# A change to a kernel

A Trainium2 kernel in raw Bass. Each change is traced through the code before it is run; then its result is given, and at the end why.

## The inputs

From the reference program:

~~~python
kernel_name = 'mk_adaln_attn_ffn_d1_seqx_r8_8cbaf1'
~~~

The reference program's inputs, by name, type and shape:

~~~text
x: float32 [128, 32, 256]
itok_B_0_7: int32 [128]
itok_B_1_198: int32 [128]
L0_cond_weights: float32 [8, 32, 32]
L0_attn_wq: float32 [256, 256]
L0_attn_wk: float32 [256, 256]
L0_attn_wv: float32 [256, 256]
L0_attn_wp: float32 [256, 256]
L0_cond2_weights: float32 [200, 32, 32]
L0_ffn_router_w: float32 [256, 16]
L0_ffn_gate_w: float32 [16, 256, 96]
L0_ffn_up_w: float32 [16, 256, 96]
L0_ffn_down_w: float32 [16, 96, 256]
~~~

## The kernel

This version passes the check below. Parts that the changes do not touch are left out, as marked.

~~~python
import concourse.bass as bass
from concourse import mybir
from contextlib import ExitStack
P = 128
BATCH, SEQ, D = 128, 32, 256
TOKENS = BATCH * SEQ
TILES = TOKENS // P
TG = 4
GROUPS = TILES // TG
GT = TG * P
BT = P // SEQ
KC = D // P
H, HD = 16, 16
HC = P // HD
VW = HD + 1
SLOTS = 4
E, F, TOPK = 16, 96, 2
ROW = D + 2
PITCH = TOKENS + P
EXPERT_TILES = (TOKENS * TOPK + E * (P - 1)) // P + 1
LAG = 3
DEEP = 8
TF, FIN = 2, 4
PADS = 16
EPS = 1e-5
MAGIC = 1.5 * 2.0 ** 23
QMAX = 127.0
NEG = -1e37
C_MIN = 1e-25
Y_ROWS = TOKENS * TOPK
# ... lines 31 to 34 left out
ALU = mybir.AluOpType
ACT = mybir.ActivationFunctionType
AX = mybir.AxisListType
def build(nc, x, sub, cond, w_mix1, wq, wk, wv, wp, w_mix2, w_router, w_gate, w_up, w_down, out):
    with ExitStack() as ctx:
        build_in(ctx, nc, x, sub, cond, w_mix1, wq, wk, wv, wp, w_mix2, w_router, w_gate, w_up, w_down, out)
def build_in(ctx, nc, x, sub, cond, w_mix1, wq, wk, wv, wp, w_mix2, w_router, w_gate, w_up, w_down, out):
    def sb(name, shape, dt=fp32):
        return ctx.enter_context(nc.sbuf_tensor(name, shape, dt))
    def sem(name):
        return ctx.enter_context(nc.semaphore(name))
    mix_d = [nc.dram_tensor(f"mix{i}_d", [BATCH, SEQ * SEQ], fp32, kind="Internal").ap() for i in range(2)]
    v_d = nc.dram_tensor("v_d", [GT, H * VW], fp32, kind="Internal").ap()
    routed = nc.dram_tensor("routed", [E * PITCH, ROW], fp32, kind="Internal").ap()
    y_d = nc.dram_tensor("y_d", [Y_ROWS, D], fp32, kind="Internal").ap()
    X = sb("X", [P, TILES, D])
    arena = sb("arena", [P, 2 * KC * HC * GT])
    KX_WORDS = KC * HC * GT
# ... lines 53 to 73 left out
    before = sb("before", [P, P], bf16)
# ... lines 75 to 103 left out
    sc = [sb(f"sc{i}", [P, H, SEQ]) for i in range(2)]
    mx = [sb(f"mx{i}", [P, H]) for i in range(2)]
# ... lines 106 to 118 left out
    both = sb("both", [P, TG, E], bf16)
# ... lines 120 to 127 left out
    GU_WORDS, DW_WORDS, PAD_WORDS = KC * E * 2 * F, E * D, PADS * ROW
    gu = arena[:, 0:GU_WORDS].rearrange("p (c e f) -> p c e f", c=KC, e=E)
    dw = arena[0:F, GU_WORDS:GU_WORDS + DW_WORDS].rearrange("p (e d) -> p e d", e=E)
    PAD_AT = GU_WORDS + DW_WORDS
    pad = arena[:, PAD_AT:PAD_AT + PAD_WORDS].rearrange("p (k r) -> p k r", r=ROW)
    FIN_WORDS = TF * TOPK * D
# ... lines 134 to 156 left out
    bank = [ctx.enter_context(nc.psum_tensor(f"bank{i}", [P, 512], fp32)) for i in range(8)]
    ps_a, ps_q, ps_k, ps_pt, ps_o, ps_c = bank[0], bank[1], bank[2], bank[5], bank[6], bank[7]
    ps_s = [bank[3], bank[4]]
    ps_h = [ps_c, ps_a]
    ids_in, w_in, rw_in = sem("ids_in"), sem("w_in"), sem("rw_in")
    mix_got, mix_put, mix_in = [[sem(f"{n}{i}") for i in range(m)] for n, m in (("mix_got", 2), ("mix_put", 3), ("mix_in", 3))]
    x_in = [sem("x_in0"), sem("x_in1")]
    const_ok, mixz_ok, zero0_ok, zero1_ok = sem("const_ok"), sem("mixz_ok"), sem("zero0_ok"), sem("zero1_ok")
    wabs_ok, am_sum, am_ok, wT_ps, wT_ok = [sem(n) for n in ("wabs_ok", "am_sum", "am_ok", "wT_ps", "wT_ok")]
    bd1_ok, bd2_ok, causal_ok = sem("bd1_ok"), sem("bd2_ok"), sem("causal_ok")
    y_ready, var_ok, rstd_ok, centred, s1_ok, z1_ok, z2_ok, q1_ok, q2_ok = [sem(n) for n in ("y_ready", "var_ok", "rstd_ok", "centred", "s1_ok", "z1_ok", "z2_ok", "q1_ok", "q2_ok")]
    diag_ok, xqT_ready, xqT_copied, srow_ready, srow_copied = [sem(n) for n in ("diag_ok", "xqT_ready", "xqT_copied", "srow_ready", "srow_copied")]
    q_ready, q_copied, k_ready, k_scaled, v_ready, v_copied = [sem(n) for n in ("q_ready", "q_copied", "k_ready", "k_scaled", "v_ready", "v_copied")]
    kx_in, v_put, vx_in = sem("kx_in"), sem("v_put"), sem("vx_in")
    sc_ready, sub_ok, exp_ok = [sem(n) for n in ("sc_ready", "sub_ok", "exp_ok")]
    pT_ready, pT_copied, o_ready, o_ok = [sem(n) for n in ("pT_ready", "pT_copied", "o_ready", "o_ok")]
    oqT_ready, oqT_copied, proj_ready, x1_ok, h_ready, h_copied = [sem(n) for n in ("oqT_ready", "oqT_copied", "proj_ready", "x1_ok", "h_ready", "h_copied")]
    hT_ready, hT_copied, scT_ready, scT_copied, rt_ready, rsub_ok, rexp_ok, both_ok, rank_ready, rank_used, pos_ok, scattered = [
        sem(n) for n in ("hT_ready", "hT_copied", "scT_ready", "scT_copied", "rt_ready", "rsub_ok", "rexp_ok", "both_ok", "rank_ready", "rank_used", "pos_ok", "scattered")]
    gu_in, dw_in, pad_ok, padi_ok, padded, first_row_ok, expert_ok = [
        sem(n) for n in ("gu_in", "dw_in", "pad_ok", "padi_ok", "padded", "first_row_ok", "expert_ok")]
    xe_in = [sem(f"xe_in{i}") for i in range(DEEP)]
    y_put = [sem(f"y_put{i}") for i in range(DEEP)]
    xeT_ready, xeT_copied, gu_ready, silu_ok, hh_ok, hhT_ready, hhT_copied, ye_ready, ye_copied = [
        sem(n) for n in ("xeT_ready", "xeT_copied", "gu_ready", "silu_ok", "hh_ok", "hhT_ready", "hhT_copied", "ye_ready", "ye_copied")]
    fin_in = [sem(f"fin_in{i}") for i in range(FIN)]
    passed = sem("passed")
    pair_ok, fin_ok, out_put = sem("pair_ok"), sem("fin_ok"), sem("out_put")
    def wait(eng, s, g, per_group, nth, lag=0):
        if isinstance(g, int) and g < lag:
            return
        eng.wait_ge(s, (g - lag) * per_group + nth)
    def pipeline(eng, iteration, without_a, without_b):
        iteration(0, 0, None, None, None, 0)
        iteration(1, 1, 0, None, None, 1)
        iteration(2, 2, 1, 0, None, 0)
        iteration(3, 3, 2, 1, 0, 1)
        with eng.Fori(2, GROUPS // 2) as i:
            iteration(2 * i, 2 * i, 2 * i - 1, 2 * i - 2, 2 * i - 3, 0)
            iteration(2 * i + 1, 2 * i + 1, 2 * i, 2 * i - 1, 2 * i - 2, 1)
        without_a(GROUPS, None, GROUPS - 1, GROUPS - 2, GROUPS - 3, 0)
        without_b(GROUPS + 1, None, None, GROUPS - 1, GROUPS - 2, 1)
        without_b(GROUPS + 2, None, None, None, GROUPS - 1, 0)
    def both_of(a, c):
        if a is None and c is None:
            return None
        return slice(0 if a is not None else 1, 2 if c is not None else 1)
    def stand(eng):
        eng.sem_inc(passed, 1)
    def since(eng, s, k, ago, first=1):
        if isinstance(k, int) and k < ago:
            return
        eng.wait_ge(s, k - ago + first)
    def tiles(eng, step, begin=None):
        for i in range(2):
            got = begin(i) if begin else None
            for j in range(DEEP):
                step(DEEP * i + j, j, i, got)
        with eng.Fori(2, EXPERT_TILES // DEEP) as i:
            got = begin(i) if begin else None
            for j in range(DEEP):
                step(DEEP * i + j, j, i, got)
        got = begin(EXPERT_TILES // DEEP) if begin else None
        for k in range(EXPERT_TILES, EXPERT_TILES + LAG):
            step(k, k % DEEP, k // DEEP, got)
    def put_before(eng, j, i, ago):
        turn = i - 1 if j < ago else i
        if not (isinstance(turn, int) and turn < 1):
            eng.wait_ge(y_put[(j - ago) % DEEP], 16 * turn)
    def registers(eng, name, n, i):
        turn = i if isinstance(i, int) else "n"
        return [eng.alloc_register(f"{name}{m}_{turn}") for m in range(n)]
    def parts(eng, step):
        for j in range(FIN):
            step(j, j, 0)
        with eng.Fori(1, TILES // (TF * FIN)) as i:
            for j in range(FIN):
                step(FIN * i + j, j, i)
# ... lines 235 to 239 left out
    with nc.Block() as block:
        @block.sync
        def _(sp):
            sp.dma_start(ids[:, 0:1], sub.unsqueeze(1)).then_inc(ids_in, 16)
            sp.dma_start(ids[:, 1:2], cond.unsqueeze(1)).then_inc(ids_in, 16)
            for i, w in enumerate((wq, wk, wv, wp)):
                sp.dma_start(w_nat[:, i], w.rearrange("(o p) d -> p o d", p=P)).then_inc(w_in, 16)
            def load_x(g):
                sp.dma_start(X[:, g * TG:(g + 1) * TG, :], x_v[:, g * TG:(g + 1) * TG, :]).then_inc(x_in[g % 2], 16)
            def regroup(i, t0, t1, part):
                put = mix_d[i][t0 * BT:t1 * BT, :]
                sp.dma_start(put, mix_rows[i][t0 * BT:t1 * BT, :]).then_inc(mix_put[part], 16)
                if part < 2:
                    load_x(part)
                sp.wait_ge(mix_put[part], 16)
                sp.dma_start(mix[i][:, t0:t1, :], put.rearrange("b (c d) -> (b c) d", d=SEQ).rearrange("(t p) d -> p t d", p=P)).then_inc(mix_in[part], 16)
            sp.wait_ge(mix_got[0], 16)
            sp.wait_ge(mixz_ok, 1)
# ... lines 258 to 262 left out
            def spread_k(g, par):
                if g is None:
                    return
                wait(sp, k_scaled, g, 2, 2)
                wait(sp, sc_ready, g, TG, TG, lag=2)
                if isinstance(g, int) and g < 2:
                    sp.wait_ge((zero0_ok, zero1_ok)[g], 1)
                for h in range(HC):
                    rows = slice(h * HD, (h + 1) * HD)
                    sp.dma_start(kx[par][rows, :, h, :], kT[rows, :, :]).then_inc(kx_in, 16)
            def spread_v(g):
                if g is None:
                    return
                wait(sp, v_copied, g, 2, 2)
                wait(sp, vx_in, g, 16 * SLOTS, 16 * SLOTS, lag=1)
                sp.dma_start(v_rows, v_sb[:, :, :, :].rearrange("p t h r -> p t (h r)")).then_inc(v_put, 16)
                wait(sp, v_put, g, 16, 16)
                wait(sp, o_ready, g, TG, TG, lag=1)
                for s in range(SLOTS):
                    sp.dma_start(vx[s * SEQ:(s + 1) * SEQ, :, s, :], v_slots[s]).then_inc(vx_in, 16)
            def iteration(it, a, b, c, d, par):
                spread_k(a, par)
                spread_v(a)
# ... lines 286 to 288 left out
            pipeline(sp, iteration, iteration, iteration)
            sp.wait_ge(sc_ready, TILES - TG)
            E_PIECE = E // 2
            pieces = [(half_, c, e) for half_ in range(2) for c in range(KC) for e in range(0, E, E_PIECE)]
            for n, (half_, c, e) in enumerate(pieces):
                if n:
                    sp.wait_ge(gu_in, 16 * n)
                sp.dma_start(gu[:, c, e:e + E_PIECE, half_ * F:(half_ + 1) * F],
                             (w_gate, w_up)[half_][e:e + E_PIECE, c * P:(c + 1) * P, :].rearrange("e p f -> p e f")).then_inc(gu_in, 16)
            sp.wait_ge(sc_ready, TILES)
            for n in range(2):
                if n:
# ... lines 301 to 303 left out
            def first_rows(i):
                if isinstance(i, int) and i >= EXPERT_TILES // DEEP:
                    return None
                rows = registers(sp, "row", DEEP, i)
                sp.load(rows, first_row[0:1, bass.ds(DEEP * i, DEEP)])
                if isinstance(i, int) and i == 0:
                    sp.wait_ge(scattered, 16 * TOPK * TILES)
                    sp.wait_ge(padded, 16)
                return [sp.snap(r, donate=True, min_val=0, max_val=E * PITCH - P) for r in rows]
            def load_rows(k, j, i, row):
                if isinstance(k, int) and k >= EXPERT_TILES:
                    return
                since(sp, hh_ok, k, DEEP)
                sp.dma_start(xe[j], routed[bass.ds(row[j], P), :]).then_inc(xe_in[j], 16)
# ... lines 318 to 320 left out
            def load_pair(q, j, i):
                wait(sp, fin_ok, q, 1, 1, lag=FIN)
                sp.dma_start(fin[j], y_v[:, bass.ds(q * TF, TF), :, :]).then_inc(fin_in[j], 16)
# ... lines 324 to 326 left out
        def _(pool):
# ... lines 328 to 348 left out
            g_.tensor_copy(ident_b[:, :], ident[:, :]).then_inc(const_ok, 1)
            pool.wait_ge(ids_in, 32)
            for i, table in enumerate((w_mix1, w_mix2)):
                g_.indirect_dma_start(mix_rows[i], None, table.rearrange("s c d -> s (c d)"),
# ... lines 353 to 355 left out
            g_.memset(vx[:, :, :, :], 0.0)
            pool.wait_ge(mix_in[0], 16)
            def spread(dst, i, g):
                src = mix[i][:, bass.ds(g * TG, TG), :].unsqueeze(2).to_broadcast([P, TG, BT, SEQ])
                return g_.tensor_tensor(dst[:, :, :, :], src, own[:, :].unsqueeze(1).unsqueeze(3).to_broadcast([P, TG, BT, SEQ]), ALU.mult)
            def spread1(g, par):
                if g is not None:
                    wait(pool, y_ready, g, 2, 2, lag=2)
                    spread(bd1[par], 0, g).then_inc(bd1_ok, 1)
            def spread2(g, par):
                if g is not None:
                    if isinstance(g, int) and g == 0:
                        pool.wait_ge(mix_in[2], 16)
                    wait(pool, h_ready, g, 2, 2, lag=2)
                    spread(bd2[par], 1, g).then_inc(bd2_ok, 1)
            spread1(0, 0)
            g_.memset(kx[0][:, :, :, :], 0.0).then_inc(zero0_ok, 1)
            def rstd_(it, which):
                if which is not None:
                    wait(pool, var_ok, it, 1, 1)
                    g_.tensor_tensor(rstd[:, which, :], veps[:, which, :], half[:, which, :], ALU.pow).then_inc(rstd_ok, 1)
            def diag_(g):
                if g is not None:
                    wait(pool, s1_ok, g, 1, 1)
                    wait(pool, srow_ready, g, 1, 1, lag=1)
                    g_.tensor_tensor(diag[:, :, :], ident[:, :].unsqueeze(1).to_broadcast([P, TG, P]),
                                     s1[:, :].unsqueeze(2).to_broadcast([P, TG, P]), ALU.mult).then_inc(diag_ok, 1)
            def scatter(g, t):
                if g is not None:
                    if t == 0:
                        wait(pool, pos_ok, g, 1, 1)
                        wait(pool, h_copied, g, 2, 2)
                        stand(pool)
                    for k in range(TOPK):
                        g_.indirect_dma_start(routed, bass.IndirectOffsetOnAxis(ap=posi[:, t, k:k + 1], axis=0),
                                              hrow[:, t, k, :], None).then_inc(scattered, 16)
            def last_zeros(it):
                if isinstance(it, int) and it == 0:
                    pool.wait_ge(wT_ps, 1)
                    for part in range(3):
                        pool.wait_ge(mix_put[part], 16)
                    g_.memset(kx[1][:, :, :, :], 0.0).then_inc(zero1_ok, 1)
            def zero_pad(it):
                if isinstance(it, int) and it == GROUPS + 2:
                    pool.wait_ge(sc_ready, TILES)
                    g_.memset(pad[:, :, :], 0.0).then_inc(pad_ok, 1)
            def put_pad(it):
                if isinstance(it, int) and it == GROUPS + 2:
                    pool.wait_ge(padi_ok, 1)
                    g_.indirect_dma_start(routed, bass.IndirectOffsetOnAxis(ap=pad_i[:, 0:1], axis=0), pad.rearrange("p k r -> p (k r)"), None).then_inc(padded, 16)
            def next_spread1(a, par):
                if a is not None:
                    if isinstance(a, int) and a == 0:
                        pool.wait_ge(mix_in[1], 16)
                    spread1(a + 1, 1 - par)
            def iteration(it, a, b, c, d, par):
                spread2(c, par)
                scatter(d, 0)
                rstd_(it, both_of(a, c))
                zero_pad(it)
                scatter(d, 1)
                diag_(a)
                next_spread1(a, par)
                put_pad(it)
                scatter(d, 2)
                scatter(d, 3)
                last_zeros(it)
            def without_a(it, a, b, c, d, par):
                scatter(d, 0)
                rstd_(it, both_of(a, c))
                scatter(d, 1)
                spread2(c, par)
                scatter(d, 2)
                scatter(d, 3)
            def without_b(it, a, b, c, d, par):
                zero_pad(it)
                scatter(d, 0)
                rstd_(it, both_of(a, c))
                put_pad(it)
                scatter(d, 1)
                scatter(d, 2)
                spread2(c, par)
                scatter(d, 3)
            pipeline(pool, iteration, without_a, without_b)
            def put_rows(k, j, i, _):
                if isinstance(k, int) and k < 3:
                    return
                since(pool, ye_copied, k, 3)
                stand(pool)
                n = (j - 3) % DEEP
                g_.indirect_dma_start(y_d, bass.IndirectOffsetOnAxis(ap=di[:, n:n + 1], axis=0), ye[n], None,
                                      bounds_check=Y_ROWS - 1, oob_is_err=False).then_inc(y_put[n], 16)
            tiles(pool, put_rows)
            def add_pair(q, j, i):
                pool.wait_ge(fin_in[j], 16 * i + 16)
                g_.tensor_tensor(fin[j][:, :, 0, :], fin[j][:, :, 0, :], fin[j][:, :, 1, :], ALU.add).then_inc(pair_ok, 1)
            parts(pool, add_pair)
        @block.scalar
        def _(act):
            a_ = nc.scalar
            act.wait_ge(wT_ps, 1)
            for i in range(2):
                a_.activation(wT[:, 2 * i:2 * i + 2, :, :], ps_s[i][:, :].bitcast(bf16).rearrange("p (w c o) -> p w c o", w=2, c=KC), ACT.Copy).then_inc(wT_ok, 1)
            def centre(it, a):
                if a is None:
                    return
                wait(act, var_ok, it, 1, 1)
                wait(act, z1_ok, a, 1, 1, lag=1)
                for t in range(TG):
                    last = a_.activation(cen[:, 0, t, :], (ps_q, ps_k)[t // 2][:, (t % 2) * D:(t % 2 + 1) * D], ACT.Identity, bias=nmean[:, 0, t:t + 1])
                last.then_inc(centred, 1)
            def whole(g, n, z_ok, read, done):
                if g is None:
                    return
                wait(act, z_ok, g, 1, 1)
                wait(act, read, g, 1, 1, lag=1)
                a_.activation(qn[:, n, :, :], cen[:, n, :, :], ACT.Copy, bias=-MAGIC).then_inc(done, 1)
            def copy_T(g, ready, dst, src, free, per, done):
                if g is None:
                    return
                wait(act, ready, g, 1, 1)
                wait(act, free, g, per, per, lag=1)
                a_.activation(dst[:, :, :], src[:, :].bitcast(bf16).rearrange("p (c t) -> p c t", c=KC), ACT.Copy).then_inc(done, 1)
            def copy_srow(g):
                if g is None:
                    return
                wait(act, srow_ready, g, 1, 1)
                wait(act, k_scaled, g, 2, 2, lag=1)
                a_.activation(s_row[:, :], ps_a[:, :], ACT.Copy).then_inc(srow_copied, 1)
            def copy_q(g, par, cc):
                if g is None:
                    return
                wait(act, q_ready, g, 2, cc + 1)
                wait(act, sc_ready, g, TG, TG, lag=2)
                a_.activation(qT[par][:, cc, :], ps_q[:, :], ACT.Copy).then_inc(q_copied, 1)
            def copy_v(g, n):
                if g is None:
                    return
                wait(act, v_ready, g, 2, n + 1)
                wait(act, s1_ok, g, 1, 1)
                wait(act, v_put, g, 16, 16, lag=1)
                src = (ps_q, ps_k)[n]
                for k in range(2):
                    t = 2 * n + k
                    last = a_.activation(v_sb[:, t, :, 0:HD], src[:, k * D:(k + 1) * D].rearrange("p (h r) -> p h r", h=H), ACT.Copy, scale=s_v[:, t:t + 1])
                last.then_inc(v_copied, 1)
            def exp_(g, par, t):
                if g is None:
                    return
                wait(act, sub_ok, g, TG, t + 1)
                if t >= 2:
                    wait(act, pT_ready, g, TG, t - 1)
                else:
                    wait(act, pT_ready, g, TG, TG + t - 1, lag=1)
                a_.activation(pr[t % 2][:, :, :, :].rearrange("p c s j -> p s c j"),
                              sc[t % 2][:, :, :].rearrange("p (s c) j -> p s c j", c=SLOTS), ACT.Exp, scale=s_qk[par][:, t:t + 1]).then_inc(exp_ok, 1)
            def copy_pT(g, t):
                if g is None:
                    return
                wait(act, pT_ready, g, TG, t + 1)
                if t >= 2:
                    wait(act, o_ready, g, TG, t - 1)
                else:
                    wait(act, o_ready, g, TG, TG + t - 1, lag=1)
                a_.activation(pT[t % 2][:, :, :], ps_pt[:, :].rearrange("p (c i) -> p c i", c=SLOTS), ACT.Copy).then_inc(pT_copied, 1)
            def copy_h(g, n):
                if g is None:
                    return
                wait(act, h_ready, g, 2, n + 1)
                wait(act, scattered, g, 16 * TG * TOPK, 16 * TG * TOPK, lag=1)
                for k in range(TOPK):
                    last = a_.activation(hrow[:, 2 * n:2 * n + 2, k, 0:D], ps_h[n][:, :].rearrange("p (t d) -> p t d", t=2), ACT.Copy)
                last.then_inc(h_copied, 1)
            def copy_hT(g, n):
                if g is None:
                    return
                wait(act, hT_ready, g, 2, n + 1)
                wait(act, scT_ready, g, 1, 1, lag=1)
                a_.activation(hT[:, :, 2 * n * P:(2 * n + 2) * P], ps_h[n][:, :].rearrange("p (c t) -> p c t", c=KC), ACT.Copy).then_inc(hT_copied, 1)
            def copy_scT(g):
                if g is None:
                    return
                wait(act, scT_ready, g, 1, 1)
                wait(act, rt_ready, g, 1, 1, lag=1)
                a_.activation(scT[:, :], ps_c[0:E, :], ACT.Copy).then_inc(scT_copied, 1)
            def exp_router(g):
                if g is None:
                    return
                wait(act, rsub_ok, g, 1, 1)
                a_.activation(rexp[:, :, :], rsub[:, :, :], ACT.Exp).then_inc(rexp_ok, 1)
            def iteration(it, a, b, c, d, par):
                centre(it, a)
                exp_(b, 1 - par, 0)
                copy_pT(b, 0)
                whole(a, 0, z1_ok, xqT_ready, q1_ok)
                whole(c, 1, z2_ok, oqT_ready, q2_ok)
                copy_T(a, xqT_ready, xq, ps_a, v_ready, 2, xqT_copied)
                copy_T(c, oqT_ready, oq, ps_c, proj_ready, 2, oqT_copied)
                exp_(b, 1 - par, 1)
                copy_srow(a)
                copy_pT(b, 1)
                exp_(b, 1 - par, 2)
                copy_q(a, par, 0)
                copy_h(c, 0)
                copy_h(c, 1)
                copy_pT(b, 2)
                copy_hT(c, 0)
                exp_(b, 1 - par, 3)
                copy_hT(c, 1)
                copy_scT(c)
                copy_q(a, par, 1)
                copy_pT(b, 3)
                exp_router(c)
                copy_v(a, 0)
                copy_v(a, 1)
            def without_a(it, a, b, c, d, par):
                exp_(b, 1 - par, 0)
                whole(c, 1, z2_ok, oqT_ready, q2_ok)
                copy_T(c, oqT_ready, oq, ps_c, proj_ready, 2, oqT_copied)
                copy_pT(b, 0)
                exp_(b, 1 - par, 1)
                exp_(b, 1 - par, 2)
                copy_pT(b, 1)
                copy_h(c, 0)
                copy_h(c, 1)
                copy_pT(b, 2)
                copy_hT(c, 0)
                copy_hT(c, 1)
                exp_(b, 1 - par, 3)
                copy_scT(c)
                copy_pT(b, 3)
                exp_router(c)
            def without_b(it, a, b, c, d, par):
                whole(c, 1, z2_ok, oqT_ready, q2_ok)
                copy_T(c, oqT_ready, oq, ps_c, proj_ready, 2, oqT_copied)
                copy_h(c, 0)
                copy_h(c, 1)
                copy_hT(c, 0)
                copy_hT(c, 1)
                copy_scT(c)
                exp_router(c)
# ... lines 597 to 599 left out
            def step(k, j, i, _):
                if not (isinstance(k, int) and k >= EXPERT_TILES):
                    since(act, xeT_ready, k, 0)
                    since(act, gu_ready, k, 2)
                    a_.activation(xeT[j % 2], bank[j % 2][:, 0:D].rearrange("p (c t) -> p c t", c=KC), ACT.Copy).then_inc(xeT_copied, 1)
                if not (isinstance(k, int) and not 1 <= k <= EXPERT_TILES):
                    n = (j + 1) % 2
                    since(act, gu_ready, k, 1)
                    since(act, hh_ok, k, 3)
                    a_.activation(sg[n], bank[2 + n][:, 0:F], ACT.Silu).then_inc(silu_ok, 1)
                if not (isinstance(k, int) and k < 3):
                    n = (j - 3) % DEEP
                    since(act, ye_ready, k, 3)
                    put_before(act, j, i, 3)
                    a_.activation(ye[n], bank[6 + n % 2][:, 0:D], ACT.Copy).then_inc(ye_copied, 1)
            tiles(act, step)
            def put_out(q, j, i):
                wait(act, fin_ok, q, 1, 1)
                act.dma_start(out_v[:, bass.ds(q * TF, TF), :], X[:, bass.ds(q * TF, TF), :]).then_inc(out_put, 16)
            parts(act, put_out)
        @block.vector
        def _(dve):
            v = nc.vector
            dve.wait_ge(w_in, 64)
            v.tensor_reduce(wabs[:, :], w_nat[:, :, :, :], AX.XY, ALU.add, apply_absolute_value=True).then_inc(wabs_ok, 1)
            dve.wait_ge(am_sum, 1)
            v.tensor_scalar(am[:, :], bank[0][:, 0:4], 1.0 / (D * D), None, ALU.mult)
# ... lines 627 to 635 left out
            dve.drain()
            v.tensor_scalar(w_q[:, :, :, :], w_z[:, :, :, :], -1.0, None, ALU.max).then_inc(am_ok, 1)
            dve.wait_ge(const_ok, 1)
            v.tensor_tensor(seen[:, :, :], seen[:, :, :], own[:, :].unsqueeze(2).to_broadcast([P, BT, SEQ]), ALU.mult)
            dve.drain()
            v.tensor_reduce(causal[:, :], seen[:, :, :].rearrange("p b j -> p j b"), AX.X, ALU.add)
            dve.drain()
            v.tensor_scalar(causal_b[:, :], causal[:, :], 1.0, -NEG, ALU.subtract, ALU.mult).then_inc(causal_ok, 1)
            def stats1(g, n):
                if g is None:
                    return
                wait(dve, y_ready, g, 2, n + 1)
                for t in (2 * n, 2 * n + 1):
                    v.bn_stats(stats[:, 0, t, :], (ps_q, ps_k)[n][:, (t % 2) * D:(t % 2 + 1) * D])
            def moments(it, a, c):
                which = both_of(a, c)
                if which is None:
                    return
                dve.drain()
                for n in range(which.start, which.stop):
                    for t in range(TG):
                        v.bn_aggr(mv[:, n, t, :], stats[:, n, t, :])
                dve.drain()
                v.tensor_scalar(nmean[:, which, :], mv[:, which, :, 0], -1.0, None, ALU.mult)
                v.tensor_scalar(veps[:, which, :], mv[:, which, :, 1], EPS, None, ALU.add).then_inc(var_ok, 1)
                if c is not None:
                    for t in range(TG):
                        v.tensor_scalar(cen[:, 1, t, :], cen[:, 1, t, :], mv[:, 1, t, 0:1], None, ALU.subtract)
            def quantise(it, a, c, par):
                which = both_of(a, c)
                if which is None:
                    return
                if a is not None:
                    wait(dve, centred, a, 1, 1)
                    wait(dve, diag_ok, a, 1, 1, lag=1)
                    wait(dve, v_copied, a, 2, 2, lag=1)
                    wait(dve, exp_ok, a, TG, TG, lag=2)
                    stand(dve)
                dve.drain()
                v.tensor_reduce(amax[:, which, :], cen[:, which, :, :], AX.X, ALU.max, apply_absolute_value=True)
                wait(dve, rstd_ok, it, 1, 1)
                stand(dve)
                dve.drain()
                v.tensor_tensor(amax[:, which, :], amax[:, which, :], rstd[:, which, :], ALU.mult)
                dve.drain()
                v.tensor_scalar(step_of[:, which, :], amax[:, which, :], 1e-5, 1.0 / QMAX, ALU.max, ALU.mult)
                dve.drain()
                v.reciprocal(inv[:, which, :], step_of[:, which, :])
                if c is not None:
                    v.tensor_scalar(s_p[:, :], step_of[:, 1, :], am[:, 3:4], None, ALU.mult)
                if a is not None:
                    v.tensor_scalar(s_qk[par][:, :], s1, c_qk[:, 0:1], HD ** -0.5, ALU.mult, ALU.mult)
                    v.tensor_scalar(s_v[:, :], s1, am[:, 2:3], None, ALU.mult).then_inc(s1_ok, 1)
                dve.drain()
                v.tensor_tensor(mul[:, which, :], inv[:, which, :], rstd[:, which, :], ALU.mult)
                dve.drain()
                for n in range(which.start, which.stop):
                    for t in range(TG):
                        last = v.tensor_scalar(cen[:, n, t, :], cen[:, n, t, :], mul[:, n, t:t + 1], MAGIC, ALU.mult, ALU.add)
                    last.then_inc((z1_ok, z2_ok)[n], 1)
            def scale_k(g, cc):
                if g is None:
                    return
                wait(dve, k_ready, g, 2, cc + 1)
                wait(dve, srow_copied, g, 1, 1)
                wait(dve, kx_in, g, 16 * HC, 16 * HC, lag=1)
                v.tensor_tensor(kT[:, cc, :], ps_k[:, :], s_row[:, :], ALU.mult).then_inc(k_scaled, 1)
            def sub_max(g, t):
                if g is None:
                    return
                wait(dve, sc_ready, g, TG, t + 1)
                if t >= 2:
                    wait(dve, exp_ok, g, TG, t - 1)
                else:
                    wait(dve, exp_ok, g, TG, TG + t - 1, lag=1)
                s = ps_s[t % 2][:, :].rearrange("p (h j) -> p h j", j=SEQ)
                v.tensor_reduce(mx[t % 2][:, :], s, AX.X, ALU.max)
                dve.drain()
                v.tensor_tensor(sc[t % 2][:, :, :], s, mx[t % 2][:, :].unsqueeze(2).to_broadcast([P, H, SEQ]), ALU.subtract).then_inc(sub_ok, 1)
            def norm_o(g, t):
                if g is None:
                    return
                wait(dve, o_ready, g, TG, t + 1)
                if t == 0:
                    wait(dve, q2_ok, g, 1, 1, lag=1)
                    if not (isinstance(g, int) and g < 1):
                        stand(dve)
                o = ps_o[:, 0:H * VW].rearrange("p (h r) -> p h r", r=VW)
                v.reciprocal(rs[:, :], o[:, :, HD])
                dve.drain()
                v.tensor_tensor(o_sb[:, t, :].rearrange("p (h r) -> p h r", r=HD), o[:, :, 0:HD], rs[:, :].unsqueeze(2).to_broadcast([P, H, HD]),
                                ALU.mult).then_inc(o_ok, 1)
                dve.drain()
                v.bn_stats(stats[:, 1, t, :], o_sb[:, t, :])
            def residual(g, n):
                if g is None:
                    return
                wait(dve, proj_ready, g, 2, n + 1)
                for k in range(2):
                    t = 2 * n + k
                    xt = X[:, bass.ds(g * TG + t, 1), :].rearrange("p o d -> p (o d)")
                    last = v.scalar_tensor_tensor(out=xt, in0=ps_h[n][:, k * D:(k + 1) * D], scalar=s_p[:, t:t + 1], in1=xt, op0=ALU.mult, op1=ALU.add)
                last.then_inc(x1_ok, 1)
            def route(g):
                if g is None:
                    return
                wait(dve, rt_ready, g, 1, 1)
                logits = ps_c[:, 0:TG * E].rearrange("p (t e) -> p t e", e=E)
                v.tensor_reduce(rmax[:, :], logits, AX.X, ALU.max)
                dve.drain()
                v.tensor_tensor(rsub[:, :, :], logits, rmax[:, :].unsqueeze(2).to_broadcast([P, TG, E]), ALU.subtract).then_inc(rsub_ok, 1)
            def choose(g):
                if g is None:
# ... lines 749 to 768 left out
            def place(g):
                if g is None:
                    return
                wait(dve, rank_ready, g, 1, 1)
                v.tensor_tensor(pos[:, :, :], ps_a[:, 0:TG * E].rearrange("p (t e) -> p t e", e=E),
                                filled[:, :].unsqueeze(1).to_broadcast([P, TG, E]), ALU.add)
                dve.drain()
                v.tensor_tensor(filled[:, :], filled[:, :], ps_a[:, TG * E:(TG + 1) * E], ALU.add).then_inc(rank_used, 1)
                v.tensor_tensor(posh[:, :, :, :], hot[:, :, :, :], pos[:, :, :].unsqueeze(2).to_broadcast([P, TG, TOPK, E]), ALU.mult)
                dve.drain()
                v.tensor_reduce(posf[:, :, :], posh[:, :, :, :], AX.X, ALU.add)
                dve.drain()
                v.tensor_copy(posi[:, :, :], posf[:, :, :]).then_inc(pos_ok, 1)
            def iteration(it, a, b, c, d, par):
                place(d)
                stats1(a, 0)
                stats1(a, 1)
                moments(it, a, c)
                sub_max(b, 0)
                quantise(it, a, c, par)
                sub_max(b, 1)
                sub_max(b, 2)
                residual(c, 0)
                residual(c, 1)
                norm_o(b, 0)
                sub_max(b, 3)
                scale_k(a, 0)
                norm_o(b, 1)
                scale_k(a, 1)
                norm_o(b, 2)
                route(c)
                choose(c)
                norm_o(b, 3)
            def without_a(it, a, b, c, d, par):
                place(d)
                moments(it, a, c)
                sub_max(b, 0)
                quantise(it, a, c, par)
                sub_max(b, 1)
                sub_max(b, 2)
                residual(c, 0)
                residual(c, 1)
                norm_o(b, 0)
                sub_max(b, 3)
                norm_o(b, 1)
                norm_o(b, 2)
                route(c)
                choose(c)
                norm_o(b, 3)
            def without_b(it, a, b, c, d, par):
                place(d)
                moments(it, a, c)
                quantise(it, a, c, par)
                residual(c, 0)
                residual(c, 1)
                route(c)
                choose(c)
# ... lines 826 to 886 left out
            def add_x(q, j, i):
                wait(dve, pair_ok, q, 1, 1)
                xq_ = X[:, bass.ds(q * TF, TF), :]
                v.tensor_tensor(xq_, xq_, fin[j][:, :, 0, :], ALU.add).then_inc(fin_ok, 1)
            parts(dve, add_x)
        @block.tensor
        def _(pe):
# ... lines 894 to 934 left out
            def spread_s(g):
                if g is None:
                    return
                wait(pe, diag_ok, g, 1, 1)
                wait(pe, xqT_copied, g, 1, 1)
                t_.matmul(ps_a[:, :], ones[:, :], diag[:, :, :].rearrange("p t q -> p (t q)"), start=True, stop=True).then_inc(srow_ready, 1)
            def project_T(g, w, cc, ps, done):
                for c in range(KC):
                    last = t_.matmul(ps[:, :], wT[:, w, c, cc * P:(cc + 1) * P], xq[:, c, :], start=(c == 0), stop=(c == KC - 1))
                last.then_inc(done, 1)
# ... lines 945 to 958 left out
            def project_v(g, n):
                if g is None:
                    return
                if n == 0:
                    wait(pe, q_copied, g, 2, 2)
                else:
                    wait(pe, k_scaled, g, 2, 2)
                for k in range(2):
                    t = 2 * n + k
                    for c in range(KC):
                        last = t_.matmul((ps_q, ps_k)[n][:, k * D:(k + 1) * D], xq[:, c, t * P:(t + 1) * P], wT[:, 2, c, :], start=(c == 0), stop=(c == KC - 1))
                last.then_inc(v_ready, 1)
            def scores(g, par, t):
                if g is None:
                    return
                if t == 0:
                    wait(pe, kx_in, g, 16 * HC, 16 * HC)
                    wait(pe, q_copied, g, 2, 2)
                if isinstance(g, int) and g == 0 and t == 0:
                    pe.wait_ge(causal_ok, 1)
                if t >= 2:
                    wait(pe, sub_ok, g, TG, t - 1)
                else:
                    wait(pe, sub_ok, g, TG, TG + t - 1, lag=1)
                t_.matmul(ps_s[t % 2][:, :], ident_b[:, :], causal_b[:, :].unsqueeze(1).to_broadcast([P, H, SEQ]), start=True, stop=False, skip_group_check=True)
                for c in range(KC):
                    for b in range(BT):
                        cols = slice(t * P + b * SEQ, t * P + (b + 1) * SEQ)
                        last = t_.matmul(ps_s[t % 2][b * SEQ:(b + 1) * SEQ, c * HC * SEQ:(c + 1) * HC * SEQ], qT[par][:, c, cols], kx[par][:, c, :, cols],
                                         start=False, stop=True, skip_group_check=True)
                last.then_inc(sc_ready, 1)
            def transpose_p(g, t):
                if g is None:
                    return
                wait(pe, exp_ok, g, TG, t + 1)
                if t > 0:
                    wait(pe, pT_copied, g, TG, t)
                else:
                    wait(pe, pT_copied, g, TG, TG, lag=1)
                for c in range(SLOTS):
                    last = t_.transpose(ps_pt[:, c * P:(c + 1) * P], pr[t % 2][:, c, :, :].rearrange("p s j -> p (s j)"), ident[:, :])
                last.then_inc(pT_ready, 1)
# ... lines 1001 to 1029 left out
            def mix2(g, par, n):
                if g is None:
                    return
                if n == 0:
                    wait(pe, bd2_ok, g, 1, 1)
                wait(pe, x1_ok, g, 2, n + 1)
                for k in range(2):
                    t = 2 * n + k
                    last = t_.matmul(ps_h[n][:, k * D:(k + 1) * D], bd2[par][:, t, :, :].rearrange("p b d -> p (b d)"),
                                     X[:, bass.ds(g * TG + t, 1), :].rearrange("p o d -> p (o d)"), start=True, stop=True)
                last.then_inc(h_ready, 1)
            def transpose_h(g, n):
                if g is None:
                    return
                wait(pe, h_copied, g, 2, n + 1)
                for k in range(2):
                    for c in range(KC):
                        last = t_.transpose(ps_h[n][:, (c * 2 + k) * P:(c * 2 + k + 1) * P], hrow[:, 2 * n + k, 0, c * P:(c + 1) * P], ident[:, :])
                last.then_inc(hT_ready, 1)
            def router(g):
                if g is None:
                    return
                if isinstance(g, int) and g == 0:
                    pe.wait_ge(rw_in, 16)
                wait(pe, hT_copied, g, 2, 2)
                for c in range(KC):
                    last = t_.matmul(ps_c[0:E, :], rw[:, c, :], hT[:, c, :], start=(c == 0), stop=(c == KC - 1))
                last.then_inc(scT_ready, 1)
            def logits(g):
                if g is None:
                    return
                wait(pe, scT_copied, g, 1, 1)
                stand(pe)
                for t in range(TG):
                    last = t_.transpose(ps_c[:, t * E:(t + 1) * E], scT[:, t * P:(t + 1) * P], ident[0:E, 0:E])
                last.then_inc(rt_ready, 1)
# ... lines 1066 to 1080 left out
            def iteration(it, a, b, c, d, par):
                mix1(a, par, 0)
                mix1(a, par, 1)
                rank(d)
                scores(b, 1 - par, 0)
                scores(b, 1 - par, 1)
                transpose_p(b, 0)
                scores(b, 1 - par, 2)
                attend(b, 1 - par, 0)
                transpose_q(a, 0, q1_ok, ps_a, xqT_ready)
                transpose_q(c, 1, q2_ok, ps_c, oqT_ready)
                scores(b, 1 - par, 3)
                spread_s(a)
                project_o(c, 0)
                transpose_p(b, 1)
                project_o(c, 1)
                project_qk(a, 0)
                mix2(c, par, 0)
                mix2(c, par, 1)
                attend(b, 1 - par, 1)
                transpose_p(b, 2)
                transpose_h(c, 0)
                transpose_h(c, 1)
                project_qk(a, 1)
                attend(b, 1 - par, 2)
                router(c)
                transpose_p(b, 3)
                logits(c)
                project_v(a, 0)
                project_v(a, 1)
                attend(b, 1 - par, 3)
            def without_a(it, a, b, c, d, par):
                rank(d)
                scores(b, 1 - par, 0)
                scores(b, 1 - par, 1)
                scores(b, 1 - par, 2)
                transpose_p(b, 0)
                transpose_q(c, 1, q2_ok, ps_c, oqT_ready)
                project_o(c, 0)
                scores(b, 1 - par, 3)
                project_o(c, 1)
                attend(b, 1 - par, 0)
                transpose_p(b, 1)
                mix2(c, par, 0)
                mix2(c, par, 1)
                attend(b, 1 - par, 1)
                transpose_p(b, 2)
                transpose_h(c, 0)
                transpose_h(c, 1)
                attend(b, 1 - par, 2)
                router(c)
                transpose_p(b, 3)
                logits(c)
                attend(b, 1 - par, 3)
            def without_b(it, a, b, c, d, par):
                rank(d)
                transpose_q(c, 1, q2_ok, ps_c, oqT_ready)
                project_o(c, 0)
                project_o(c, 1)
                mix2(c, par, 0)
                mix2(c, par, 1)
                transpose_h(c, 0)
                transpose_h(c, 1)
                router(c)
                logits(c)
# ... lines 1146 to 1149 left out
            def experts_of(i):
                experts = registers(pe, "expert", DEEP + 2, i)
                if isinstance(i, int) and i >= EXPERT_TILES // DEEP:
                    experts = experts[:LAG + 2]
                pe.load(experts, expert_of[0:1, bass.ds(DEEP * i, len(experts))])
                return [pe.snap(r, donate=True, min_val=0, max_val=E - 1) for r in experts]
# ... lines 1156 to 1180 left out
_INS = ["x", "itok_B_0_7", "itok_B_1_198", "L0_cond_weights", "L0_attn_wq", "L0_attn_wk", "L0_attn_wv", "L0_attn_wp",
        "L0_cond2_weights", "L0_ffn_router_w", "L0_ffn_gate_w", "L0_ffn_up_w", "L0_ffn_down_w"]
def kernel(**inputs):
# ... lines 1184 to 1188 left out
    for name in _INS:
        a = _np.ascontiguousarray(inputs[name])
        arrays[f"in_{name}"] = a
        args.append(nc.dram_tensor(f"in_{name}", a.shape, mybir.dt.from_np(a.dtype), kind="ExternalInput").ap())
    args.append(nc.dram_tensor("out_x", (BATCH, SEQ, D), fp32, kind="ExternalOutput").ap())
# ... lines 1194 to 1197 left out
~~~

## The check

Each version is built for the chip and then run in the instruction-level simulator with its race detector on. The run must end, and the outputs must be finite and agree with the reference within bounds. A version can fail by a data race, a semaphore race, a deadlock, NaN or inf, wrong values, a read of memory that it has not written, or a refusal by the build. The simulator fills memory that was never written with NaN and refuses most reads of bytes that still belong to an earlier tile.

## Change 1, to the kernel above

~~~diff
--- before.py
+++ after.py
@@ -168,7 +168,7 @@
     diag_ok, xqT_ready, xqT_copied, srow_ready, srow_copied = [sem(n) for n in ("diag_ok", "xqT_ready", "xqT_copied", "srow_ready", "srow_copied")]
     q_ready, q_copied, k_ready, k_scaled, v_ready, v_copied = [sem(n) for n in ("q_ready", "q_copied", "k_ready", "k_scaled", "v_ready", "v_copied")]
     kx_in, v_put, vx_in = sem("kx_in"), sem("v_put"), sem("vx_in")
-    sc_ready, sub_ok, exp_ok = [sem(n) for n in ("sc_ready", "sub_ok", "exp_ok")]
+    sc_ready, sc_copied, mx_ok, sub_ok, exp_ok = [sem(n) for n in ("sc_ready", "sc_copied", "mx_ok", "sub_ok", "exp_ok")]
     pT_ready, pT_copied, o_ready, o_ok = [sem(n) for n in ("pT_ready", "pT_copied", "o_ready", "o_ok")]
     oqT_ready, oqT_copied, proj_ready, x1_ok, h_ready, h_copied = [sem(n) for n in ("oqT_ready", "oqT_copied", "proj_ready", "x1_ok", "h_ready", "h_copied")]
     hT_ready, hT_copied, scT_ready, scT_copied, rt_ready, rsub_ok, rexp_ok, both_ok, rank_ready, rank_used, pos_ok, scattered = [
@@ -380,6 +380,13 @@
                     wait(pool, srow_ready, g, 1, 1, lag=1)
                     g_.tensor_tensor(diag[:, :, :], ident[:, :].unsqueeze(1).to_broadcast([P, TG, P]),
                                      s1[:, :].unsqueeze(2).to_broadcast([P, TG, P]), ALU.mult).then_inc(diag_ok, 1)
+            def sub_max(g, t):
+                if g is not None:
+                    wait(pool, mx_ok, g, TG, t + 1)
+                    wait(pool, sc_copied, g, TG, t + 1)
+                    stand(pool)
+                    g_.tensor_tensor(sc[t % 2][:, :, :], sc[t % 2][:, :, :], mx[t % 2][:, :].unsqueeze(2).to_broadcast([P, H, SEQ]),
+                                     ALU.subtract).then_inc(sub_ok, 1)
             def scatter(g, t):
                 if g is not None:
                     if t == 0:
@@ -412,21 +419,29 @@
                 spread2(c, par)
                 scatter(d, 0)
                 rstd_(it, both_of(a, c))
+                sub_max(b, 0)
                 zero_pad(it)
                 scatter(d, 1)
                 diag_(a)
                 next_spread1(a, par)
                 put_pad(it)
                 scatter(d, 2)
+                sub_max(b, 1)
                 scatter(d, 3)
+                sub_max(b, 2)
                 last_zeros(it)
+                sub_max(b, 3)
             def without_a(it, a, b, c, d, par):
                 scatter(d, 0)
                 rstd_(it, both_of(a, c))
+                sub_max(b, 0)
                 scatter(d, 1)
                 spread2(c, par)
                 scatter(d, 2)
                 scatter(d, 3)
+                sub_max(b, 1)
+                sub_max(b, 2)
+                sub_max(b, 3)
             def without_b(it, a, b, c, d, par):
                 zero_pad(it)
                 scatter(d, 0)
@@ -499,6 +514,15 @@
                     t = 2 * n + k
                     last = a_.activation(v_sb[:, t, :, 0:HD], src[:, k * D:(k + 1) * D].rearrange("p (h r) -> p h r", h=H), ACT.Copy, scale=s_v[:, t:t + 1])
                 last.then_inc(v_copied, 1)
+            def copy_sc(g, t):
+                if g is None:
+                    return
+                wait(act, sc_ready, g, TG, t + 1)
+                if t >= 2:
+                    wait(act, exp_ok, g, TG, t - 1)
+                else:
+                    wait(act, exp_ok, g, TG, TG + t - 1, lag=1)
+                a_.activation(sc[t % 2][:, :, :].rearrange("p h j -> p (h j)"), ps_s[t % 2][:, :], ACT.Copy).then_inc(sc_copied, 1)
             def exp_(g, par, t):
                 if g is None:
                     return
@@ -545,13 +569,17 @@
                 a_.activation(rexp[:, :, :], rsub[:, :, :], ACT.Exp).then_inc(rexp_ok, 1)
             def iteration(it, a, b, c, d, par):
                 centre(it, a)
+                copy_sc(b, 0)
+                copy_sc(b, 1)
                 exp_(b, 1 - par, 0)
                 copy_pT(b, 0)
+                copy_sc(b, 2)
                 whole(a, 0, z1_ok, xqT_ready, q1_ok)
                 whole(c, 1, z2_ok, oqT_ready, q2_ok)
                 copy_T(a, xqT_ready, xq, ps_a, v_ready, 2, xqT_copied)
                 copy_T(c, oqT_ready, oq, ps_c, proj_ready, 2, oqT_copied)
                 exp_(b, 1 - par, 1)
+                copy_sc(b, 3)
                 copy_srow(a)
                 copy_pT(b, 1)
                 exp_(b, 1 - par, 2)
@@ -569,11 +597,15 @@
                 copy_v(a, 0)
                 copy_v(a, 1)
             def without_a(it, a, b, c, d, par):
+                copy_sc(b, 0)
+                copy_sc(b, 1)
                 exp_(b, 1 - par, 0)
+                copy_sc(b, 2)
                 whole(c, 1, z2_ok, oqT_ready, q2_ok)
                 copy_T(c, oqT_ready, oq, ps_c, proj_ready, 2, oqT_copied)
                 copy_pT(b, 0)
                 exp_(b, 1 - par, 1)
+                copy_sc(b, 3)
                 exp_(b, 1 - par, 2)
                 copy_pT(b, 1)
                 copy_h(c, 0)
@@ -700,18 +732,16 @@
                 wait(dve, srow_copied, g, 1, 1)
                 wait(dve, kx_in, g, 16 * HC, 16 * HC, lag=1)
                 v.tensor_tensor(kT[:, cc, :], ps_k[:, :], s_row[:, :], ALU.mult).then_inc(k_scaled, 1)
-            def sub_max(g, t):
+            def row_max(g, t):
                 if g is None:
                     return
                 wait(dve, sc_ready, g, TG, t + 1)
                 if t >= 2:
-                    wait(dve, exp_ok, g, TG, t - 1)
+                    wait(dve, sub_ok, g, TG, t - 1)
                 else:
-                    wait(dve, exp_ok, g, TG, TG + t - 1, lag=1)
+                    wait(dve, sub_ok, g, TG, TG + t - 1, lag=1)
                 s = ps_s[t % 2][:, :].rearrange("p (h j) -> p h j", j=SEQ)
-                v.tensor_reduce(mx[t % 2][:, :], s, AX.X, ALU.max)
-                dve.drain()
-                v.tensor_tensor(sc[t % 2][:, :, :], s, mx[t % 2][:, :].unsqueeze(2).to_broadcast([P, H, SEQ]), ALU.subtract).then_inc(sub_ok, 1)
+                v.tensor_reduce(mx[t % 2][:, :], s, AX.X, ALU.max).then_inc(mx_ok, 1)
             def norm_o(g, t):
                 if g is None:
                     return
@@ -784,14 +814,14 @@
                 stats1(a, 0)
                 stats1(a, 1)
                 moments(it, a, c)
-                sub_max(b, 0)
+                row_max(b, 0)
                 quantise(it, a, c, par)
-                sub_max(b, 1)
-                sub_max(b, 2)
+                row_max(b, 1)
+                row_max(b, 2)
                 residual(c, 0)
                 residual(c, 1)
                 norm_o(b, 0)
-                sub_max(b, 3)
+                row_max(b, 3)
                 scale_k(a, 0)
                 norm_o(b, 1)
                 scale_k(a, 1)
@@ -802,14 +832,14 @@
             def without_a(it, a, b, c, d, par):
                 place(d)
                 moments(it, a, c)
-                sub_max(b, 0)
+                row_max(b, 0)
                 quantise(it, a, c, par)
-                sub_max(b, 1)
-                sub_max(b, 2)
+                row_max(b, 1)
+                row_max(b, 2)
                 residual(c, 0)
                 residual(c, 1)
                 norm_o(b, 0)
-                sub_max(b, 3)
+                row_max(b, 3)
                 norm_o(b, 1)
                 norm_o(b, 2)
                 route(c)
@@ -977,9 +1007,11 @@
                 if isinstance(g, int) and g == 0 and t == 0:
                     pe.wait_ge(causal_ok, 1)
                 if t >= 2:
-                    wait(pe, sub_ok, g, TG, t - 1)
+                    wait(pe, mx_ok, g, TG, t - 1)
+                    wait(pe, sc_copied, g, TG, t - 1)
                 else:
-                    wait(pe, sub_ok, g, TG, TG + t - 1, lag=1)
+                    wait(pe, mx_ok, g, TG, TG + t - 1, lag=1)
+                    wait(pe, sc_copied, g, TG, TG + t - 1, lag=1)
                 t_.matmul(ps_s[t % 2][:, :], ident_b[:, :], causal_b[:, :].unsqueeze(1).to_broadcast([P, H, SEQ]), start=True, stop=False, skip_group_check=True)
                 for c in range(KC):
                     for b in range(BT):
~~~

### Trace

1. The hunks, in order.
 - Semaphores: `sc_copied` and `mx_ok` are added.
 - Pool: a new `sub_max` subtracts `mx[t % 2]` from `sc[t % 2]` in place and increments `sub_ok`.
 - Pool order: four `sub_max(b, t)` calls go into `iteration` and four into `without_a`.
 - ScalarE: a new `copy_sc` copies `ps_s[t % 2]` (bank 3 or 4) to `sc[t % 2]` and increments `sc_copied`.
 - ScalarE order: four calls go into each of the two bodies.
 - VectorE: `sub_max` becomes `row_max`, which reduces `ps_s[t % 2]` into `mx[t % 2]` and increments `mx_ok`. Its release wait moves from `exp_ok` to `sub_ok`, and the subtraction and its drain go.
 - VectorE order: the calls are renamed.
 - TensorE: `scores` waits on `mx_ok` and `sc_copied` instead of `sub_ok`.

2. Are the new operands legal? Pool's `sub_max` touches only `sc` and `mx`, both made with `sb(...)`, so it has no PSUM operand. Both are fp32: `sc` is `[P, H, SEQ]`, and `mx` is `[P, H]` broadcast over 32. `copy_sc` reads 512 fp32 of one bank and writes 16·32 = 512 fp32. `row_max` is the former reduction. Shapes agree. No memory is added. The printed semaphore list is near 113, so two more stay below the 256 on the core, of which some are reserved.

3. Who increments each name? `mx_ok` comes only from VectorE, `sc_copied` only from ScalarE, `sub_ok` now only from Pool, each once per tile in tile order. The thresholds are `4g + t + 1` for tile t. For release at t = 2 the threshold is `4g + 1`, which is tile 0. For t = 0 with `lag=1` it is `4(g-1) + 3`, which is tile 2 of the previous group. In both cases that is the previous user of the same slot. At g = 0 and t < 2, `g < lag` returns and nothing has used the slot. The counts hold at g = 0, in the loop, and at g = 15 in `without_a`.

4. Is `sc` safe? Write: `copy_sc(t)` waits `exp_ok` for t−2, so the earlier `Exp` has read the slot. Pool then waits `sc_copied` for t, and `exp_` waits `sub_ok` for t. Write, in-place update and read are chained by semaphores. Tile 2 of group 0 shows it: `copy_sc` needs `exp_ok >= 1`, Pool needs `sc_copied >= 3`, and `exp_` needs `sub_ok >= 3`.

5. Is `mx` safe? `row_max(t)` waits `sub_ok` for t−2, and Pool increments that only after reading the slot. Pool waits `mx_ok` for t before it reads. The removed drain ordered two VectorE operations of which only one remains, so the semaphore replaces it.

6. Can TensorE overwrite a score bank too early? `scores` waits for both readers: `mx_ok` and `sc_copied` of t−2, for example both >= 1 before tile 2 of group 0. The bank's next write therefore follows both reads. For the later expert phase, the last `transpose_p` waits `exp_ok`, which follows `sub_ok`, and Pool's increment followed both `mx_ok` and `sc_copied`. Those reads are behind it as well.

7. Does the new Pool position deadlock `iteration`? Take a middle trip.
 - VectorE issues `moments`, then `row_max(b, 0)`, before `quantise`. Pool gives `rstd_ok` before `sub_max(b, 0)`.
 - ScalarE has done `centre`, then copies tiles 0 and 1. Their scores are TensorE's first two, and need only the previous group's releases.
 - `sub_ok` for 0 lets `exp_(0)` run, then `transpose_p(0)` and `copy_pT(0)`. `scores(2)` needs only `mx_ok` and `sc_copied` for 0, so `copy_sc(2)` proceeds.
 - `quantise` gives `s1_ok` for `diag_`. `row_max(1)` follows, and Pool reaches `sub_max(1)` after scatters that depend on `place(d)` and the earlier `h_copied`.
 - `scores(3)` needs tile 1's copy and maximum, both available without `exp_(1)`. `copy_sc(3)` then follows `exp_(1)`.
 - `sub_max(2)` comes after `scatter(d, 3)`, so `copy_h(c, 0)`, which waits on the previous group's scatters, is not cut off by `exp_(2)`.
 - `row_max(3)` follows `norm_o(b, 0)`. TensorE issues `attend(b, 0)` before `scores(3)`; the body of `attend` is partly left out.
 No cycle appears in the printed lines.

8. `without_a` has a different order. Pool does `sub_max(0)` before `spread2(c)`, then tiles 1 to 3 after the scatters. TensorE issues three scores before `transpose_p(0)`. Tile 2 needs only `mx_ok` and `sc_copied` for tile 0, and ScalarE has `copy_sc(0)` first. `exp_(2)` stands before `copy_pT(1)`, but its `pT_ready` threshold is `4g + 1`, met by `transpose_p(0)`. `row_max(2)` needs `sub_ok` for tile 0 and `sub_max(2)` needs tile 2's copy, which precedes. The chain advances. On the first trip b is `None`, so `last_zeros` precedes any new wait.

9. What orders the two readers of one score bank? Before, VectorE was the bank's only reader:
 `v.tensor_reduce(mx[t % 2][:, :], s, AX.X, ALU.max)` and then its own subtraction.
 Now VectorE's `row_max` waits `sc_ready` at `4g + t + 1` and `sub_ok` for t−2. ScalarE's `copy_sc` waits the same `sc_ready` threshold and `exp_ok` for t−2. Neither waits on `mx_ok` or `sc_copied` of the same tile. Take g = 0, t = 0: after one increment of `sc_ready`, ScalarE may read all 512 columns of bank 3 on 128 partitions while VectorE reads the same bytes. The same holds for bank 4 with tile 1.

10. Are two reads harmless? The Trainium skill's page "PSUM — Partial Sum Buffer" says they are not: two different engines on one bank × quadrant at once raise `PSUM_COLLISION`, ScalarE read with VectorE read included, and colliding readers mostly get wrong data. It asks for a semaphore guard by bank and quadrant.

11. Could another printed wait separate them by accident? Before `copy_sc(b, 0)` ScalarE runs `centre`, which waits `var_ok`; VectorE issues `row_max(b, 0)` right after giving `var_ok`. That delays the copy relative to `moments`, not relative to the end of `row_max`. For tile 1, VectorE is held by `quantise` while ScalarE copies early, but nothing makes `row_max(1)` wait for that copy. Elsewhere the kernel does order such a pair: `centre` reads `ps_q` and `ps_k` only after `var_ok`, which follows `stats1`. The score banks have no such link for tiles 0 and 1.

12. Weighing: SBUF ordering, bank reuse, counts and progress all close. The open fault is the unordered ScalarE and VectorE access to banks 3 and 4, present from the first score tile. Its bytes are only read, so the chance of passing rests on whether the detector counts a read against a read. The bank rule counts it, so the forecast is a PSUM bank conflict between `copy_sc` and `row_max`.

Verdict before the run: it fails with a data race (chance of passing: 36 in 100).

### Result

The version failed with a data race.

~~~text
PsumBankConflict: PSUM bank conflict (core 0): Activation READ(bank3) and the earlier DVE READ(bank3) both use PSUM bank 3, partitions 0-31, and nothing orders them: the earlier instruction is DVE instruction #48 and engine Activation is only synchronized with DVE instructions through #47.
Prior Instruction I-2160 : DVE TensorReduce wait:S[sc_ready]>=1 out=[dt.float32@mx0_set:[[16, 128], [1, 16]]] in=[dt.float32@bank3_set:[[512, 128], [32, 16], [1, 32]]] op=AluOpType.max axis=AxisListType.X  update:S[mx_ok]++1
Current Instruction I-1169 : ACT Activation wait:S[sc_ready]>=1 out=[dt.float32@sc0_set:[[512, 128], [1, 512]]] in=[dt.float32@bank3_set:[[512, 128], [1, 512]], 0, 1, 0] func=ActivationFunctionType.Copy  update:S[sc_copied]++1
~~~

## Trying a fix

Steps 9 to 11 of the trace found this fault: DVE's `row_max` and Activation's `copy_sc` both wait only `sc_ready` >= 1 before reading bank 3. The repair must order each pair; `row_max` should wait for the copy, because `copy_sc(b, 3)` precedes `copy_srow(a)`, on which `project_o(c, 1)` and `residual(c, 1)` likely depend.

~~~diff
--- before.py
+++ after.py
@@ -737,4 +737,5 @@
                     return
                 wait(dve, sc_ready, g, TG, t + 1)
+                wait(dve, sc_copied, g, TG, t + 1)
                 if t >= 2:
                     wait(dve, sub_ok, g, TG, t - 1)
~~~

Every maximum now follows the copy of its own tile, in bank 3 and bank 4; the next copy follows new scores, which already wait `mx_ok`. The new risk is a cycle. `copy_sc(b, 2)` needs only tile 0's chain, and `copy_sc(b, 3)` needs `quantise` and `sub_max(b, 1)`, all issued ahead of `row_max(b, 3)`. The same holds in `without_a`. Left-out TensorE waits and a hidden second fault remain, so passing is likely but not sure. Chance of passing: 80 in 100.

The patched version passed the check.

The run confirms that one wait per tile removes the conflict in banks 3 and 4, and that no cycle hides behind it; the patched version was not run on a chip. It cures the fault; the price is that `row_max`, and with it what VectorE issues next, cannot start before the copy of its tile has ended. "needs only tile 0's chain" is false: `copy_sc(b, 2)` also needs `scores(b, 2)` and follows `copy_sc(b, 1)`. Choosing `row_max` rested partly on left-out waits of `project_o`.

## Why change 1 failed

The deciding rule is on the Trainium skill's PSUM page: two engines may not use one bank and quadrant unordered, read against read included. In the passing kernel VectorE alone read a score tile, through its own reduction and subtraction.

A chip would be at risk too: that page measures ScalarE-read with VectorE-read collisions as `PSUM_COLLISION`, with mostly wrong data. Whether these two reads overlap in time on silicon was not run.

The trace in hindsight. The forecast was right, by the right cause. Steps 9 and 10 decided it. Step 3 is false in "at g = 15": `TILES` is 32, so `GROUPS` is 8 and the last group, which `without_a` handles, is 7; the counts hold there too. Its "nothing has used the slot" is false for the score banks, which hold the transposed weights in setup. Step 7 is false in "need only the previous group's releases": `scores` at t = 0 also waits for its own group's `kx_in` and `q_copied`. Step 9 is false in "VectorE was the bank's only reader": ScalarE reads `ps_s[i]` for `wT` in setup, and `bank[2 + n]` with n = 1, which is bank 3, in the expert phase; it held only for score tiles. Step 11 is false in "right after giving `var_ok`" where c is set: four `cen` subtractions come between. Its "Before `copy_sc(b, 0)` ScalarE runs `centre`" holds only in `iteration`; `without_a` begins with `copy_sc(b, 0)`. The result settles step 12's doubt: the detector counts a read against a read. Step 7 left `attend` open. The failing version was not run to the end, but the patched version, which only adds a wait to it, ran through without a deadlock.

To carry over. When a change lets a second engine read a PSUM bank, check that a semaphore orders the two readers wherever they touch the same quadrant of it; a shared wait on the producer does not, and read against read still conflicts.
